# A change to a kernel

A Trainium2 kernel in raw Bass. Each change is traced through the code before it is run; then its result is given, and at the end why.

## The inputs

From the reference program:

~~~python
kernel_name = 'mk_seq_preln_d1_jaxref_r8_eccf03'
_drawn_inputs = setup_inputs
def setup_inputs(seed: int=0):
    np.random.seed(seed)
    _w = jnp.asarray
    def _L0_attn_setup():
        import jax, jax.numpy as jnp
        import numpy as np
        BATCH, SEQ, HIDDEN = (2, 512, 512)
        HEADS, HEAD_DIM, BLOCK = (32, 128, 32)
        LAYER_IDX, N_LAYERS = (1, 32)
        EPS = 1e-05
        def _decays():
            base = 1.0 / 2.0 ** (8.0 / HEADS)
            exponent = jnp.arange(HEADS, dtype=jnp.float32) + 1.0
            factor = 1.0 - LAYER_IDX / (N_LAYERS - 1 + 1e-05) + 1e-05
            slope = (base ** exponent * factor)[:, None, None]
            r = jnp.arange(BLOCK, dtype=jnp.float32) + 1.0
            q_decay = jnp.exp(-slope * r[:, None])
            k_decay = jnp.exp(-slope * (BLOCK - r)[:, None])
            diff = r[:, None] - r[None, :]
            diag = slope[None] * diff[None, None]
            diag = jnp.where(diag >= 0, -diag, -jnp.inf)
            diag_decay = jnp.exp(diag)
            block_decay = jnp.exp(-slope * BLOCK)
            return (q_decay, k_decay, diag_decay, block_decay)
        key = jax.random.key(seed)
        ks = jax.random.split(key, 5)
        s = 0.02
        return {'hidden_states': jax.random.normal(ks[0], (BATCH, SEQ, HIDDEN), jnp.float32), 'qkv_w': jax.random.normal(ks[1], (3 * HEADS * HEAD_DIM, HIDDEN), jnp.float32) * s, 'out_w': jax.random.normal(ks[2], (HIDDEN, HEADS * HEAD_DIM), jnp.float32) * s, 'gate_w': jax.random.normal(ks[3], (HEADS * HEAD_DIM, HIDDEN), jnp.float32) * s, 'norm_w': jnp.ones((HEADS * HEAD_DIM,), jnp.float32)}
    _L0_attn_in = _L0_attn_setup()
    def _L0_ffn_setup():
        import jax, jax.numpy as jnp
        import numpy as np
        TOP_K = 2
        key = jax.random.key(seed)
        k0, k1, k2 = jax.random.split(key, 3)
        B, S, D, H, E = (4, 256, 512, 512, 8)
        sc = 1.0 / np.sqrt(D).astype(np.float32)
        x = jax.random.normal(k0, (B, S, D), dtype=jnp.float32)
        W_gate = jax.random.normal(k1, (D, E), dtype=jnp.float32) * sc
        b_gate = jnp.zeros((E,), dtype=jnp.float32)
        W_e = jax.random.normal(k2, (E, D, H), dtype=jnp.float32) * sc
        b_e = jnp.zeros((E, H), dtype=jnp.float32)
        return {'x': x, 'W_gate': W_gate, 'b_gate': b_gate, 'W_e': W_e, 'b_e': b_e}
    _L0_ffn_in = _L0_ffn_setup()
    _d = {'L0_attn_hidden_states': _L0_attn_in['hidden_states'], 'L0_attn_qkv_w': _L0_attn_in['qkv_w'], 'L0_attn_out_w': _L0_attn_in['out_w'], 'L0_attn_gate_w': _L0_attn_in['gate_w'], 'L0_attn_norm_w': _L0_attn_in['norm_w'], 'L0_ffn_W_gate': _L0_ffn_in['W_gate'], 'L0_ffn_b_gate': _L0_ffn_in['b_gate'], 'L0_ffn_W_e': _L0_ffn_in['W_e'], 'L0_ffn_b_e': _L0_ffn_in['b_e']}
    _x0 = _d['L0_attn_hidden_states']
    _d['L0_attn_hidden_states'] = jax.random.normal(jax.random.fold_in(jax.random.key(seed), 1), (1, 1024, 512), dtype=_x0.dtype)
    del _x0
    return _d
def setup_inputs(seed=0):
    import zlib
    import numpy as np
    out = dict(_drawn_inputs(seed))
    spreads = {'L0_attn_norm_w': (1.0, 0.2), 'L0_ffn_b_gate': (0.0, 0.1), 'L0_ffn_b_e': (0.0, 0.1)}
    factors = {}
    for name, (base, spread) in spreads.items():
        noise = np.random.default_rng([zlib.crc32(name.encode()), seed]).standard_normal(out[name].shape)
        drawn = base * np.exp(spread * noise) if base else spread * noise
        out[name] = jnp.asarray(drawn.astype(out[name].dtype))
    for name, factor in factors.items():
        out[name] = (out[name] * factor).astype(out[name].dtype)
    return out
~~~

## The kernel

This version passes the check below. Parts that the changes do not touch are left out, as marked.

~~~python
from contextlib import ExitStack
import numpy as np
import concourse.bass as bass
from concourse import mybir
from concourse.alu_op_type import AluOpType as ALU
F32 = mybir.dt.float32
F32R = mybir.dt.float32r
BF16 = mybir.dt.bfloat16
I32 = mybir.dt.int32
ACT = mybir.ActivationFunctionType
AX_X = mybir.AxisListType.X
P = 128
TOKENS, HID = 1024, 512
HEADS, HD = 32, 128
EXPERTS, TOP_K = 8, 2
EPS = 1e-5
TILES = TOKENS // P
HC = HID // P
HALF = TOKENS // 2
WCOLS = 3 * HD + 2 * HD
V0 = 3 * HD
BANKS = 6
ORDER = [("q", 0), ("k", 0), ("q", 1), ("k", 1), ("g", 0), ("g", 1)]
BY_HALF = [("q", 0), ("k", 0), ("g", 0), ("q", 1), ("k", 1), ("g", 1)]
COL = {"q": 0, "k": HD, "g": 2 * HD}
PIECES = BANKS * HC // TILES
MASK, QD, KD, BD, NW = 0, HD, 2 * HD, 2 * HD + 1, 2 * HD + 2
CCOLS = 2 * HD + 3
KVN = TILES - 1
G2 = 2
LAST = HEADS + 1
FIRST = 4
ROW = HID + 4
IDC = HID
SLOT_TILES = (TOP_K * TOKENS + EXPERTS * (P - 1)) // P
# ... lines 36 to 41 stand in the diff
FULL = KTH + TOP_K
SLOT = FULL + EXPERTS
ENDS = SLOT + SLOT_TILES
BASE = ENDS + EXPERTS * EXPERTS
IDS = BASE + EXPERTS
SPARE = IDS + TILES
TURNS = 3
LEAD = SPARE + TURNS
LEADS = (SLOT_TILES + TURNS - 1) // TURNS * TURNS
UPPER = LEAD + LEADS
RCOLS = UPPER + P
LANE = TURNS * P
class Phase:
    def __init__(self, base, reg=None):
        self.base, self.reg, self.half = base, reg, base % 2
    def times(self, n, plus=0):
        c = n * self.base + plus
        return c if self.reg is None else self.reg * (2 * n) + c
    def pair(self, n, plus=0):
# ... lines 61 to 70 left out
def layer(nc, x, weights, experts, head_consts, w_gate, b_gate, b_exp, route_consts, out):
    with ExitStack() as ctx:
        def sb(name, shape, dt=F32):
            return ctx.enter_context(nc.sbuf_tensor(name, shape, dt))
        def here():
            return (nc.sbuf_base + 31) // 32 * 32
        def over(name, shape, place, dt=F32):
            return nc.alloc_sbuf_tensor_at(name, shape, dt, offset=place)
        def psum(name):
            return ctx.enter_context(nc.psum_tensor(name, [P, 512], F32))
        def sem(name):
            return ctx.enter_context(nc.semaphore(name))
        early = here()
        xh = sb("xh", [P, HC, TOKENS], F32R)
        xl = sb("xl", [P, HC, TOKENS], F32R)
        wh1, wl1 = (sb(n, [P, HC, WCOLS], F32R) for n in ("wh1", "wl1"))
        qT0, kT0, gT0, qdT0 = (sb(n, [P, TOKENS]) for n in ("qT0", "kT0", "gT0", "qdT0"))
        raw0 = sb("raw0", [P, HC, WCOLS])
        raw1 = sb("raw1", [P, HC, WCOLS])
        at_last = here() - 8 * HD
        qT1, kT1, gT1, qdT1 = (sb(n, [P, TOKENS]) for n in ("qT1", "kT1", "gT1", "qdT1"))
        v = sb("v", [P, TILES, 2 * HD])
        wh0, wl0 = (sb(n, [P, HC, WCOLS], F32R) for n in ("wh0", "wl0"))
        gh = [sb(f"gh{j}", [P, TOKENS], F32R) for j in range(2)]
        gl0 = sb("gl0", [P, TOKENS], F32R)
        at_gl = here()
        gl1 = sb("gl1", [P, TOKENS], F32R)
        gl = [gl0, gl1]
        raw, wh, wl = [raw0, raw1], [wh0, wh1], [wl0, wl1]
        qT, kT, gT, qdT = [qT0, qT1], [kT0, kT1], [gT0, gT1], [qdT0, qdT1]
# ... lines 101 to 106 stand in the diff
        kv = [sb(f"kv{j}", [P, HD]) for j in range(2)]
        at_sq = here()
        sq = [sb(f"sq{j}", [P, HALF]) for j in range(2)]
        at_gt = here()
        gt = [sb(f"gt{j}", [P, HALF]) for j in range(2)]
        at_sqacc = here()
        sqacc = sb("sqacc", [P, TOKENS])
        ident = sb("ident", [P, P])
        ones = sb("ones", [P, 2])
        stats = sb("stats", [P, TILES, 6])
        mv = sb("mv", [P, TILES, 2])
        var = sb("var", [P, TILES])
        root = sb("root", [P, TILES])
        inv = sb("inv", [P, TILES])
        tmp = sb("tmp", [P, TILES])
# ... lines 122 to 127 stand in the diff
        at_piece_hi = here()
        piece_hi = sb("piece_hi", [P, HID], F32R)
        piece_lo = over("piece_lo", [P, HID], at_piece, F32R)
        wg = sb("wg", [P, HC, EXPERTS])
        bg = sb("bg", [P, EXPERTS])
        rc = sb("rc", [P, RCOLS])
        upper = sb("upper", [P, P], BF16)
        every = sb("every", [P, P], BF16)
        base = sb("base", [P, EXPERTS], BF16)
        sel = sb("sel", [P, TILES, EXPERTS], BF16)
        lg = sb("lg", [P, 2, EXPERTS])
        more = over("more", [P, 2, EXPERTS, EXPERTS], at_piece)
        rank = sb("rank", [P, 2, EXPERTS])
        pick = sb("pick", [P, 2, TOP_K, EXPERTS])
        slots = sb("slots", [P, TILES, TOP_K], I32)
        full = sb("full", [P, EXPERTS, EXPERTS])
        count = sb("count", [P, EXPERTS])
        ends = sb("ends", [P, EXPERTS])
        past = over("past", [P, SLOT_TILES, EXPERTS], at_gt)
        which = sb("which", [P, SLOT_TILES])
        start = sb("start", [P, SLOT_TILES])
        slot_expert = sb("slot_expert", [P, SLOT_TILES], I32)
# ... lines 150 to 155 stand in the diff
        be = over("be", [P, EXPERTS, HID], early)
        we = over("we", [P, EXPERTS, 2, HC * HID], early + 4 * EXPERTS * HID, F32R)
        kv_last = [over(f"kv_last{j}", [P, HD], at_last + 4 * HD * j) for j in range(2)]
        xT = [over("xT0", [P, HC, P], at_sq), over("xT1", [P, HC, P], at_gt)]
# ... lines 160 to 166 stand in the diff
        ps_vo = psum("ps_vo")
        ps_t = psum("ps_t")
        ps_s = psum("ps_s")
        ps_kv = psum("ps_kv")
        ps_o = [psum(f"ps_o{j}") for j in range(2)]
        ps_out = [ps_vo, ps_proj[0], ps_proj[1], ps_kv]
        ps_x = [ps_o[0], ps_o[1], ps_kv, ps_s]
        ps_lg = [ps_proj[1], ps_proj[1], ps_proj[1], ps_vo]
        slots_at = nc.dram_tensor("slots_at", (DUMMY + DUMMIES, P, ROW), F32).ap()
        pieces_at = [nc.dram_tensor(n, (HEADS, P, HID), F32).ap() for n in ("pieces_hi", "pieces_lo")]
        slot_rows = slots_at.rearrange("n p c -> (n p) c")
        lanes = nc.dram_tensor("lanes", (LANE + TOP_K * TOKENS, HID), F32).ap()
        x_in = [sem(f"x_in{t}") for t in range(TILES)]
        raw_in = [sem(f"raw_in{j}") for j in range(2)]
        cst_in = [sem(f"cst_in{j}") for j in range(2)]
        small_in = sem("small_in")
        blank_made = sem("blank_made")
        ids_made = sem("ids_made")
# ... lines 185 to 225 left out
        x2_ready = sem("x2_ready")
        norm_ready = sem("norm_ready")
        rs_ready = sem("rs_ready")
        rms_done = sem("rms_done")
        bits_ready = sem("bits_ready")
        xT_ready = sem("xT_ready")
        logit_done = sem("logit_done")
        sel_ready = sem("sel_ready")
        place_done = sem("place_done")
        slot_ready = sem("slot_ready")
        scattered = sem("scattered")
        total_done = sem("total_done")
        plan_ready = sem("plan_ready")
        rows_in = [sem(f"rows_in{j}") for j in range(AHEAD)]
        gt_turned = sem("gt_turned")
        gxh_ready = sem("gxh_ready")
        gxl_ready = sem("gxl_ready")
        f_done = sem("f_done")
        z_ready = sem("z_ready")
        relu_ready = sem("relu_ready")
# ... lines 246 to 251 stand in the diff
        sum_ready = sem("sum_ready")
        step = sem("step")
        block = ctx.enter_context(nc.Block())
        G1 = TILES // 2
        GROUPS = TILES // G2
        GA, GB = HEADS - 2, HEADS - 1
        OLD = (HEADS // 2 - 2) * TILES
        PAIRED = OLD + TILES
        SEQ = [(h, s) for k in range(2) for h in (GA, GB) for s in range(k * G1, (k + 1) * G1)]
        SEQ_KV = [(h, s) for h, s in SEQ if s < KVN]
        PRE = 2
        LATE = 6
        ps_y = [ps_proj[0], ps_proj[1], ps_proj[0], ps_proj[1], ps_vo, ps_proj[0], ps_t, ps_kv]
        def chunk(h, s):
            return TILES * GA + SEQ.index((h, s))
        def chunk_kv(h, s):
            return KVN * GA + SEQ_KV.index((h, s))
        def half(h, k):
# ... lines 270 to 275 left out
        def _(sp):
# ... lines 277 to 282 left out
            sp.dma_start(bg[:, :], b_gate.broadcast_to([P, EXPERTS])).then_inc(small_in, 16)
# ... lines 284 to 286 left out
            for k in range(DUMMIES):
                sp.dma_start(slots_at[DUMMY + k], blank[:, :]).then_inc(blanked, 16)
            def phase(g):
                attend, project, goes_out, before = g.flags()
                j = g.half
                if project:
# ... lines 293 to 300 left out
                    for k in range(2):
                        sp.dma_start(slots_at[g.times(2, k)], blank[:, :]).then_inc(blanked, 16)
# ... lines 303 to 311 left out
            phase(Phase(GA))
            phase(Phase(GB))
            def weight(k, e):
                return we[:, e, k, :].bitcast(F32).rearrange("p (c h) -> p c h", c=HC), pieces_at[k][HC * e:HC * (e + 1)].rearrange("c p h -> p c h")
            def expert(e):
                for k in range(2):
                    sp.dma_start(*weight(k, e)).then_inc(we_in[e], 16)
            sp.wait_ge(proj_done, BANKS * HEADS)
            sp.wait_ge(piece_sent, 32 * HEADS)
            sp.dma_start(be[:, :, :].rearrange("p e h -> p (e h)"),
                         b_exp.broadcast_to([P, EXPERTS * HID])).then_inc(be_in, 16)
            expert(0)
            sp.wait_ge(y_done, PAIRED)
            expert(1)
            sp.wait_ge(o_done, half(GA, 1) + 1)
            sp.wait_ge(gt_ready, half(GA, 1) + 1)
            expert(2)
            expert(3)
            sp.wait_ge(o_done, 2 * HEADS)
# ... lines 331 to 344 stand in the diff
                expert(e)
            for n in range(AHEAD, SLOT_TILES):
                if n == AHEAD + 5:
                    for e in range(LATE, EXPERTS):
                        sp.wait_ge(we_in[e], 32)
                        sp.sem_inc(at_hand, 1)
                at = nc.sync.value_load(slot_tile[0:1, n:n + 1], min_val=0, max_val=DUMMY + DUMMIES - 1)
                sp.wait_ge(gt_turned, n - AHEAD + 1)
                sp.wait_ge(goes_ready, n - AHEAD + 1)
                sp.dma_start(rows[n % AHEAD][:, :], slots_at[at]).then_inc(rows_in[n % AHEAD], 16)
            sp.wait_ge(order_ready, 2)
            firsts = [nc.sync.value_load(first_lane[0:1, j:j + 1], min_val=16 * 2, max_val=16 * landed(SLOT_TILES - 1))
                      for j in range(TURNS)]
            for j in range(TURNS):
                sp.wait_ge(f_added[j], firsts[j])
            for k in range(2):
                sp.dma_start(given[0][:, k * G1:(k + 1) * G1, :],
                             lanes[LANE + TOKENS + k * HALF:LANE + TOKENS + (k + 1) * HALF, :].rearrange(
                                 "(t p) h -> p t h", p=P)).then_inc(first_in, 16)
            for n in range(SLOT_TILES - TURNS, SLOT_TILES):
# ... lines 365 to 372 left out
        def _(pool):
            nc.gpsimd.memset(ident[:, :], 0.0).then_inc(ident_made, 1)
            pool.wait_ge(ident_made, 1)
            nc.gpsimd.affine_select(out=ident[:, :], in_=ident[:, :], compare_op=ALU.not_equal, fill=1.0,
# ... lines 377 to 379 left out
            nc.gpsimd.memset(blank[:, :], 0.0).then_inc(blank_made, 1)
            for c in range(HC):
                pool.wait_ge(w_hi[0], c + 1)
                nc.gpsimd.tensor_tensor(wl[0][:, c, :], raw[0][:, c, :], wh[0][:, c, :].bitcast(F32),
                                        ALU.subtract).then_inc(w_lo[0], 1)
# ... lines 385 to 393 left out
            def add_squares(g, head, k):
# ... lines 395 to 397 left out
                nc.gpsimd.tensor_tensor(sqacc[:, cols], sqacc[:, cols], sq[k][:, :], ALU.add).then_inc(sq_added, 1)
            def phase(g):
# ... lines 400 to 403 left out
                if project:
                    pool.wait_ge(cst_in[j], g.pair(16, 16))
                    for k in range(2):
                        pool.wait_ge(proj_ready, g.times(BANKS, 2 * k + 1))
                        cols = slice(k * HALF, (k + 1) * HALF)
                        nc.gpsimd.tensor_tensor(
                            qdT[j][:, cols].rearrange("p (c i) -> p c i", i=P),
                            qT[j][:, cols].rearrange("p (c i) -> p c i", i=P),
                            cst[j][:, QD:QD + P].unsqueeze(1).broadcast_to([P, HALF // P, P]),
                            ALU.mult).then_inc(qd_ready, 1)
                if attend:
                    add_squares(g, -1, 0)
                if project:
                    pool.wait_ge(piece_hi_ready, g.times(1, 1))
                    nc.gpsimd.tensor_tensor(piece_lo[:, :], piece[:, :], piece_hi[:, :].bitcast(F32),
                                            ALU.subtract).then_inc(piece_lo_ready, 1)
# ... lines 420 to 425 left out
            def last_squares(h, k):
# ... lines 427 to 429 left out
                nc.gpsimd.tensor_tensor(sqacc[:, cols], sqacc[:, cols], sq[k][:, :], ALU.add).then_inc(sq_added, 1)
            def last_decayed(k):
                pool.wait_ge(proj_ready, bank("q", k))
                cols = slice(k * HALF, (k + 1) * HALF)
                nc.gpsimd.tensor_tensor(
                    qdT[1][:, cols].rearrange("p (c i) -> p c i", i=P),
                    qT[1][:, cols].rearrange("p (c i) -> p c i", i=P),
                    cst[1][:, QD:QD + P].unsqueeze(1).broadcast_to([P, HALF // P, P]),
                    ALU.mult).then_inc(qd_ready, 1)
            last_squares(GA - 1, 1)
            pool.wait_ge(cst_in[1], 16 * HEADS // 2)
            last_decayed(0)
            pool.wait_ge(piece_hi_ready, HEADS)
            nc.gpsimd.tensor_tensor(piece_lo[:, :], piece[:, :], piece_hi[:, :].bitcast(F32),
                                    ALU.subtract).then_inc(piece_lo_ready, 1)
            last_squares(GA, 0)
            last_decayed(1)
            last_squares(GB, 0)
            last_squares(GA, 1)
# ... lines 449 to 454 stand in the diff
                for k in range(TOP_K):
# ... lines 456 to 461 stand in the diff
                pool.wait_ge(goes_ready, n + 1)
                pool.wait_ge(relu_ready, n + 1)
                nc.gpsimd.indirect_dma_start(
                    lanes, bass.IndirectOffsetOnAxis(ap=goes_to[:, n:n + 1], axis=0),
                    relu[n % 4][:, :], None).then_inc(f_added[n % TURNS], 16)
            for n in range(SLOT_TILES):
                give_rows(n)
        @block.scalar
        def _(act):
            def roots(cols, count):
                act.wait_ge(var_ready, count)
                nc.scalar.activation(root[:, cols], var[:, cols], ACT.Sqrt).then_inc(root_ready, 1)
            def x_hi(n):
                t = n % TILES
                act.wait_ge(xt_done, n + 1)
                nc.scalar.activation(xh[:, :, t * P:(t + 1) * P],
                                     ps_x[n % G1][:, :].rearrange("p (c i) -> p c i", i=P),
                                     ACT.Copy).then_inc(xh_ready, 1)
            def w_hi_chunk(j, c, cols=WCOLS):
                nc.scalar.activation(wh[j][:, c, 0:cols], raw[j][:, c, 0:cols], ACT.Copy).then_inc(w_hi[j], 1)
            def phase(g):
# ... lines 483 to 494 left out
                for s in range(TILES):
                    if attend:
                        if s == 0:
                            act.wait_ge(cst_in[prev], g.pair(16, 16 * j))
                        if s < KVN:
                            act.wait_ge(t_done, g.times(KVN, s + 1 - KVN))
                            nc.scalar.activation(kn_sb[:, :], ps_t[:, 0:HD], ACT.Copy,
# ... lines 502 to 520 left out
                    if project:
                        for b, (what, th) in enumerate(ORDER):
# ... lines 523 to 536 left out
                    if s % 2 == 0:
                        if s == 0:
# ... lines 539 to 541 left out
                            elif before:
# ... lines 543 to 565 left out
            def keys(h, s):
# ... lines 567 to 569 left out
                nc.scalar.activation(kn_sb[:, :], ps_t[:, 0:HD], ACT.Copy,
# ... lines 571 to 592 left out
            def x2_norm(m):
                act.wait_ge(norm_ready, m + 1)
                for t in range(m * G2, (m + 1) * G2):
                    nc.scalar.activation(yacc[:, t, 0:HID], xs[:, t, :], ACT.Identity, bias=negm[:, t:t + 1],
# ... lines 597 to 664 left out
            def weigh(n):
# ... lines 666 to 668 left out
                nc.scalar.activation(relu[n % 4][:, :], z[n % 2][:, :], ACT.Relu,
                                     scale=1.0 / TOP_K).then_inc(relu_ready, 1)
            gathered_hi(0)
            for n in range(SLOT_TILES):
                if n + 1 < SLOT_TILES:
# ... lines 674 to 676 left out
            weigh(SLOT_TILES - 1)
        @block.vector
        def _(dve):
            links = [0]
            def link(ins):
                links[0] += 1
                ins.then_inc(step, 1)
                dve.wait_ge(step, links[0])
            def inverse_root(cols, count, dst, times=1.0):
                dve.wait_ge(root_ready, count)
                link(nc.vector.reciprocal(inv[:, cols], root[:, cols]))
                link(nc.vector.tensor_tensor(tmp[:, cols], inv[:, cols], inv[:, cols], ALU.mult))
                link(nc.vector.scalar_tensor_tensor(tmp[:, cols], tmp[:, cols], -0.5 * times, var[:, cols],
                                                    ALU.mult, ALU.mult))
                return nc.vector.scalar_tensor_tensor(dst[:, cols], tmp[:, cols], 1.5 * times, inv[:, cols],
                                                      ALU.add, ALU.mult)
            def norm_stats(t):
                link(nc.vector.bn_stats(stats[:, t, :], xs[:, t, :]))
                link(nc.vector.bn_aggr(mv[:, t, :], stats[:, t, :]))
            def variances(cols):
                nc.vector.tensor_scalar(var[:, cols], mv[:, cols, 1], EPS, None, ALU.add).then_inc(var_ready, 1)
            def normalise(cols, count):
                link(inverse_root(cols, count, rstd))
                for t in range(cols.start, cols.stop):
                    nc.vector.tensor_scalar(yacc[:, t, 0:HID], xs[:, t, :], mv[:, t, 0:1], rstd[:, t:t + 1],
                                            ALU.subtract, ALU.mult).then_inc(xn_ready, 1)
            def x_lo(n):
# ... lines 704 to 706 left out
                nc.vector.tensor_tensor(xl[:, :, cols], ps_x[n % G1][:, :].rearrange("p (c i) -> p c i", i=P),
                                        xh[:, :, cols].bitcast(F32), ALU.subtract).then_inc(xl_ready, 1)
            def w_lo_chunk(j, c, count, cols=WCOLS):
                dve.wait_ge(w_hi[j], count)
                nc.vector.tensor_tensor(wl[j][:, c, 0:cols], raw[j][:, c, 0:cols],
                                        wh[j][:, c, 0:cols].bitcast(F32), ALU.subtract).then_inc(w_lo[j], 1)
            def phase(g):
# ... lines 714 to 716 left out
                def gated(head, k):
# ... lines 718 to 720 left out
                    nc.vector.scalar_tensor_tensor(gt[k][:, :], gT[m][:, k * HALF:(k + 1) * HALF], 1.0,
                                                   ps_o[k][:, :], ALU.add, ALU.mult).then_inc(gt_ready, 1)
                def gated_lo(head, k):
# ... lines 724 to 726 left out
                    nc.vector.scalar_tensor_tensor(gl[m][:, cols], gt[k][:, :], cst[m][:, NW:NW + 1],
                                                   gh[m][:, cols].bitcast(F32),
                                                   ALU.mult, ALU.subtract).then_inc(gl_ready, 1)
                def add_y(t):
# ... lines 731 to 733 left out
                    nc.vector.tensor_tensor(yacc[:, t, 0:HID], yacc[:, t, 0:HID], ps_vo[:, :], ALU.add).then_inc(y_added, 1)
                for s in range(TILES):
                    if attend:
# ... lines 737 to 739 left out
                        nc.vector.tensor_tensor(pm_sb[:, :], ps_s[:, 0:P], cst[prev][:, MASK:MASK + P],
                                                ALU.mult).then_inc(pm_ready, 1)
# ... lines 742 to 751 left out
                    if attend and s < KVN:
# ... lines 753 to 755 left out
                        else:
                            dve.wait_ge(kv_ready, g.times(KVN, s - KVN))
                            nc.vector.scalar_tensor_tensor(kv[(s + 1) % 2][:, :], kv[s % 2][:, :],
                                                           cst[prev][:, BD:BD + 1], ps_kv[:, 0:HD],
                                                           ALU.mult, ALU.add).then_inc(kv_ready, 1)
# ... lines 761 to 788 left out
            def weighted(h, s):
# ... lines 790 to 792 left out
                nc.vector.tensor_tensor(pm_sb[:, :], ps_s[:, 0:P], cst[h - GA][:, MASK:MASK + P],
                                        ALU.mult).then_inc(pm_ready, 1)
            def state(h, s):
# ... lines 796 to 799 left out
                else:
                    dve.wait_ge(kv_ready, chunk_kv(h, s - 1) + 1)
                    nc.vector.scalar_tensor_tensor(held[(s + 1) % 2][:, :], held[s % 2][:, :],
                                                   cst[h - GA][:, BD:BD + 1], ps_kv[:, 0:HD],
                                                   ALU.mult, ALU.add).then_inc(kv_ready, 1)
            def last_gated(h, k):
# ... lines 806 to 808 left out
                nc.vector.scalar_tensor_tensor(gt[k][:, :], gT[m][:, k * HALF:(k + 1) * HALF], 1.0,
                                               ps_o[k][:, :], ALU.add, ALU.mult).then_inc(gt_ready, 1)
            def last_gated_lo(h, k):
# ... lines 812 to 814 left out
                nc.vector.scalar_tensor_tensor(gl[m][:, cols], gt[k][:, :], cst[m][:, NW:NW + 1],
                                               gh[m][:, cols].bitcast(F32),
                                               ALU.mult, ALU.subtract).then_inc(gl_ready, 1)
            def add_old(t):
                dve.wait_ge(y_done, OLD + t + 1)
                nc.vector.tensor_tensor(yacc[:, t, 0:HID], yacc[:, t, 0:HID], ps_vo[:, :], ALU.add).then_inc(y_added, 1)
            def rms(k):
                cols = slice(k * G1, (k + 1) * G1)
                dve.wait_ge(rms_done, k + 1)
                nc.vector.tensor_scalar(var[:, cols], ps_o[k][:, 0:2 * G1:2], 1.0 / (HEADS * HD), EPS,
                                        ALU.mult, ALU.add).then_inc(var_ready, 1)
                inverse_root(cols, PRE + 1 + 3 * k, rs, 0.5).then_inc(rs_ready, 1)
            def add_new(t):
                dve.wait_ge(y_last, t + 1)
                nc.vector.tensor_tensor(yacc[:, t, 0:HID], yacc[:, t, 0:HID], ps_y[t][:, :], ALU.add).then_inc(y_taken, 1)
            def x2(t):
                dve.wait_ge(rs_ready, t // G1 + 1)
                if t < G1:
                    dve.wait_ge(y_taken, t + 1)
                    total = yacc[:, t, 0:HID]
# ... lines 835 to 837 left out
                nc.vector.scalar_tensor_tensor(xs[:, t, :], total, rs[:, t:t + 1], xs[:, t, :],
                                               ALU.mult, ALU.add).then_inc(x2_ready, 1)
                dve.wait_ge(x2_ready, t + 1)
# ... lines 841 to 843 left out
            def group_norm(m):
                cols = slice(m * G2, (m + 1) * G2)
                link(inverse_root(cols, PRE + 2 + m + (m >= 2), rstd))
                nc.vector.scalar_tensor_tensor(negm[:, cols], mv[:, cols, 0], -1.0, rstd[:, cols],
                                               ALU.mult, ALU.mult).then_inc(norm_ready, 1)
            def choose(m):
# ... lines 850 to 853 left out
                link(nc.vector.tensor_tensor(lg[:, :, :], ps_lg[m][:, 0:G2 * EXPERTS].rearrange("p (t e) -> p t e", t=G2),
                                             bg[:, :].unsqueeze(1).broadcast_to([P, G2, EXPERTS]), ALU.add))
                other = lg[:, :, :].unsqueeze(2).broadcast_to(grid)
                own = lg[:, :, :].unsqueeze(3).broadcast_to(grid)
                lower = rc[:, TRI:TRI + EXPERTS * EXPERTS].rearrange("p (a b) -> p a b", a=EXPERTS)
                link(nc.vector.tensor_tensor(more[:, :, :, :], other, own, ALU.subtract))
                link(nc.vector.tensor_tensor(more[:, :, :, :], more[:, :, :, :],
                                             lower.unsqueeze(1).broadcast_to(grid), ALU.is_ge))
                link(nc.vector.tensor_reduce(rank[:, :, :], more[:, :, :, :], AX_X, ALU.add))
                nc.vector.tensor_scalar(sel[:, m * G2:(m + 1) * G2, :], rank[:, :, :], TOP_K - 0.5, None,
                                        ALU.is_lt).then_inc(sel_ready, 1)
                pairs = [P, G2, TOP_K, EXPERTS]
                kth = rc[:, KTH:KTH + TOP_K].unsqueeze(1).unsqueeze(3).broadcast_to(pairs)
                link(nc.vector.tensor_tensor(pick[:, :, :, :], rank[:, :, :].unsqueeze(2).broadcast_to(pairs), kth,
                                             ALU.is_equal))
            def place(m):
                pairs = [P, G2, TOP_K, EXPERTS]
                dve.wait_ge(place_done, G2 * (m + 1))
                spot = ps_s[:, 0:G2 * EXPERTS].rearrange("p (t e) -> p t e", t=G2).unsqueeze(2).broadcast_to(pairs)
                link(nc.vector.tensor_tensor(pick[:, :, :, :], pick[:, :, :, :], spot, ALU.mult))
                with nc.allow_low_precision(reason="sums of one whole number below 2 ** 13 and zeros"):
                    nc.vector.tensor_reduce(slots[:, m * G2:(m + 1) * G2, :], pick[:, :, :, :], AX_X,
                                            ALU.add).then_inc(slot_ready, 1)
                dve.wait_ge(slot_ready, 2 * m + 1)
                dve.wait_ge(ids_made, 1)
                nc.vector.tensor_tensor(yacc[:, m * G2:(m + 1) * G2, IDC + 1], slots[:, m * G2:(m + 1) * G2, 0],
                                        slots[:, m * G2:(m + 1) * G2, 1], ALU.max).then_inc(slot_ready, 1)
            def plan():
                grid = [P, EXPERTS, EXPERTS]
                dve.wait_ge(total_done, 1)
                link(nc.vector.tensor_tensor(full[:, :, :], ps_proj[0][:, 0:EXPERTS].unsqueeze(2).broadcast_to(grid),
                                             rc[:, FULL:FULL + EXPERTS].unsqueeze(1).broadcast_to(grid), ALU.is_gt))
                link(nc.vector.tensor_reduce(count[:, :], full[:, :, :], AX_X, ALU.add))
# ... lines 887 to 907 stand in the diff
                                            ALU.add).then_inc(order_ready, 1)
            def gathered_lo(n):
                dve.wait_ge(gxh_ready, n + 1)
                if n >= 2:
                    dve.wait_ge(f_done, n - 1)
                nc.vector.tensor_tensor(gxl[n % 2][:, :, :], ps_o[n % 2][:, :].rearrange("p (c i) -> p c i", i=P),
                                        gxh[n % 2][:, :, :].bitcast(F32), ALU.subtract).then_inc(gxl_ready, 1)
                if n == 0:
                    dve.wait_ge(order_ready, 2)
                link(nc.vector.tensor_scalar(lower[:, n:n + 1], rows[n % AHEAD][:, IDC + 1:IDC + 2], edge[:, n:n + 1],
                                             float(TOKENS), ALU.is_ge, ALU.mult))
                nc.vector.scalar_tensor_tensor(goes_to[:, n:n + 1], rows[n % AHEAD][:, IDC:IDC + 1],
                                               rc[:, SPARE + n % TURNS:SPARE + n % TURNS + 1],
                                               lower[:, n:n + 1], ALU.max, ALU.add).then_inc(goes_ready, 1)
            def add_bias(n):
                e = nc.vector.value_load(slot_expert[0:1, n:n + 1], min_val=0, max_val=EXPERTS - 1)
                dve.wait_ge(f_done, n + 1)
                if n >= 2:
                    dve.wait_ge(relu_ready, n - 1)
                nc.vector.tensor_tensor(z[n % 2][:, :], ps_out[n % 4][:, :], be[:, e, :], ALU.add).then_inc(z_ready, 1)
# ... lines 928 to 949 left out
            nc.vector.tensor_tensor(wl[0][:, :, V0:], raw[0][:, :, V0:], wh[0][:, :, V0:].bitcast(F32),
                                    ALU.subtract).then_inc(w_lo[0], 1)
# ... lines 952 to 988 left out
            weighted(GB, 7)
            last_gated(GB, 1)
            last_gated_lo(GB, 1)
            choose(0)
            rms(1)
            x2(4)
            place(0)
            x2(5)
            group_var(2)
            x2(6)
            group_norm(2)
            choose(1)
            x2(7)
            group_var(3)
            place(1)
            group_norm(3)
            choose(2)
            place(2)
# ... lines 1007 to 1013 stand in the diff
                if n >= 1:
                    add_bias(n - 1)
                if n + 1 < SLOT_TILES:
                    gathered_lo(n + 1)
            add_bias(SLOT_TILES - 1)
            dve.wait_ge(first_in, 2 * 16)
            for t in range(TILES):
                nc.vector.tensor_tensor(xs[:, t, :], xs[:, t, :], given[0][:, t, :], ALU.add).then_inc(first_added, 1)
            for t in range(TILES):
                dve.wait_ge(first_added, t + 1)
                dve.wait_ge(second_in[t], 16)
                nc.vector.tensor_tensor(xs[:, t, :], xs[:, t, :], given[1][:, t, :], ALU.add).then_inc(sum_ready, 1)
        @block.tensor
        def _(pe):
            def three(ps, stat, mov, first, last):
                nc.tensor.matmul(ps, stat[0], mov[1], start=first, stop=False)
                nc.tensor.matmul(ps, stat[0], mov[0], start=False, stop=False)
                return nc.tensor.matmul(ps, stat[1], mov[0], start=False, stop=last)
            def transpose_x(n):
# ... lines 1033 to 1036 left out
                for c in range(HC):
                    last = nc.tensor.transpose(ps_x[n % G1][:, c * P:(c + 1) * P],
                                               yacc[:, t, c * P:(c + 1) * P], ident[:, :])
                last.then_inc(xt_done, 1)
            def phase(g):
# ... lines 1042 to 1044 left out
                def scores(s):
                    cols = slice(s * P, (s + 1) * P)
                    if s < KVN:
                        need(pe, kn_ready, g.times(KVN, s - KVN))
                        nc.tensor.transpose(ps_t[:, 0:HD], kT[prev][:, cols], ident[:, :]).then_inc(t_done, 1)
# ... lines 1050 to 1133 left out
            def scores(h, s):
# ... lines 1135 to 1138 left out
                if s < KVN:
                    pe.wait_ge(kn_ready, chunk_kv(h, s))
                    nc.tensor.transpose(ps_t[:, 0:HD], kT[j][:, cols], ident[:, :]).then_inc(t_done, 1)
# ... lines 1142 to 1196 left out
            def base_tile(t):
# ... lines 1198 to 1205 left out
                nc.tensor.matmul(ps_y[t][:, :], ident[:, :], yacc[:, t, 0:HID], start=True, stop=False)
# ... lines 1207 to 1226 left out
            def turn_x2(t):
# ... lines 1228 to 1230 left out
                elif t == G1 + 1:
# ... lines 1232 to 1234 left out
                for c in range(HC):
                    last = nc.tensor.transpose(ps_o[t % 2 if t >= G1 else 0][:, c * P:(c + 1) * P],
                                               yacc[:, t, c * P:(c + 1) * P], ident[:, :])
                last.then_inc(xt_done, 1)
            def logits(t):
# ... lines 1240 to 1246 left out
                if t == 6:
                    pe.wait_ge(x2_ready, 5)
# ... lines 1249 to 1252 left out
                last.then_inc(logit_done, 1)
            def place(t):
                m = t // G2
                if t == 0:
                    pe.wait_ge(bits_ready, 3)
                    pe.wait_ge(pm_ready, TILES * HEADS)
                if m >= 1:
                    pe.wait_ge(slot_ready, 2 * m)
                pe.wait_ge(sel_ready, m + 1)
                spot = ps_s[:, t % G2 * EXPERTS:(t % G2 + 1) * EXPERTS]
                nc.tensor.matmul(spot, every[:, :], base[:, :], start=True, stop=False)
                for u in range(t):
                    nc.tensor.matmul(spot, every[:, :], sel[:, u, :], start=False, stop=False)
                nc.tensor.matmul(spot, upper[:, :], sel[:, t, :], start=False, stop=True).then_inc(place_done, 1)
            def totals():
                pe.wait_ge(sel_ready, GROUPS)
                pe.wait_ge(x2_ready, 6)
                for u in range(TILES):
# ... lines 1271 to 1280 stand in the diff
                    pe.wait_ge(gxl_ready, n - 1)
                else:
                    pe.wait_ge(xT_ready, TILES)
                for c in range(HC):
                    last = nc.tensor.transpose(ps_o[n % 2][:, c * P:(c + 1) * P],
                                               rows[n % AHEAD][:, c * P:(c + 1) * P], ident[:, :])
                last.then_inc(gt_turned, 1)
            def expert_tile(n):
                e = nc.tensor.value_load(slot_expert[0:1, n:n + 1], min_val=0, max_val=EXPERTS - 1)
                if n == 0:
                    pe.wait_ge(x2_ready, TILES)
                    pe.wait_ge(sel_ready, GROUPS)
                pe.wait_ge(at_hand, e + 1)
                if n >= 4:
                    pe.wait_ge(z_ready, n - 3)
                pe.wait_ge(gxl_ready, n + 1)
                for c in range(HC):
                    cols = slice(c * HID, (c + 1) * HID)
# ... lines 1299 to 1339 left out
            turn_x2(1)
            attended(GB, 7)
            logits(0)
            logits(1)
            base_tile(6)
            rms(1)
            new_tile(4)
            place(0)
            place(1)
            turn_x2(2)
            new_tile(5)
            turn_x2(3)
            base_tile(7)
            new_tile(6)
            logits(2)
            logits(3)
            new_tile(7)
            turn_x2(4)
# ... lines 1358 to 1379 stand in the diff
                    turn_rows(n + 1)
                expert_tile(n)
def head_constants():
    layer_idx, n_layers = 1, 32
    base = 1.0 / 2.0 ** (8.0 / HEADS)
    factor = 1.0 - layer_idx / (n_layers - 1 + 1e-05) + 1e-05
    slope = (base ** (np.arange(HEADS) + 1.0) * factor)[:, None, None]
    r = np.arange(P) + 1.0
    diff = r[None, :] - r[:, None]
    mask = np.where(diff >= 0, np.exp(-slope * np.maximum(diff, 0)), 0.0)
    qd = np.broadcast_to(np.exp(-slope * r), (HEADS, P, P))
    kd = np.exp(-slope * (P - r)[:, None])
    bd = np.broadcast_to(np.exp(-slope * P), (HEADS, P, 1))
    return np.concatenate([mask, qd, kd, bd], axis=2).astype(np.float32)
def landed(n):
    return n // TURNS + 1
def route_constants():
    c = np.zeros((P, RCOLS), np.float32)
    c[:, TRI:KTH] = np.where(np.tril(np.ones((EXPERTS, EXPERTS)), -1) > 0, 0.0,
                             np.finfo(np.float32).tiny).reshape(-1)
    c[:, KTH:FULL] = np.arange(TOP_K)
    c[:, FULL:SLOT] = P * np.arange(EXPERTS)
    c[:, SLOT:ENDS] = np.arange(SLOT_TILES)
    c[:, ENDS:BASE] = np.tril(np.ones((EXPERTS, EXPERTS))).reshape(-1)
    c[0, BASE:IDS] = AREA * np.arange(EXPERTS)
# ... lines 1405 to 1407 left out
    c[:, LEAD:UPPER] = np.where(np.arange(LEADS) < SLOT_TILES, np.arange(LEADS), 2 * SLOT_TILES)
    c[:, UPPER:] = np.triu(np.ones((P, P)), 1)
    return c
def kernel(**inputs):
    import concourse.bacc as bacc
    from concourse.bass_utils import run_bass_kernel_spmd
    a = {k.split("_", 1)[1]: np.asarray(val) for k, val in inputs.items()}
    x = np.ascontiguousarray(a["attn_hidden_states"]).reshape(TOKENS, HID)
    def transposed(w):
        return w.T.reshape(HC, P, -1).transpose(1, 0, 2)
    qkv = a["attn_qkv_w"].reshape(HEADS, 3, HD, HID)
    gate = a["attn_gate_w"].reshape(HEADS, HD, HID)
# ... lines 1420 to 1434 left out
    experts = a["ffn_W_e"].reshape(EXPERTS * HC, P, HID)
# ... lines 1436 to 1438 left out
    arrays = {
        "x": x, "weights": weights, "experts": experts, "head_consts": consts,
        "w_gate": w_gate, "b_gate": a["ffn_b_gate"].reshape(1, EXPERTS),
        "b_exp": a["ffn_b_e"].reshape(1, EXPERTS * HID),
# ... lines 1443 to 1447 left out
    out = nc.dram_tensor("out", (TOKENS, HID), F32, kind="ExternalOutput").ap()
    layer(nc, *aps, out)
    r = run_bass_kernel_spmd(nc, [arrays], core_ids=[0])
    return r.results[0]["out"].reshape(1, TOKENS, HID)
~~~

## The check

Each version is built for the chip and then run in the instruction-level simulator with its race detector on. The run must end, and the outputs must be finite and agree with the reference within bounds. A version can fail by a data race, a semaphore race, a deadlock, NaN or inf, wrong values, a read of memory that it has not written, or a refusal by the build. The simulator fills memory that was never written with NaN and refuses most reads of bytes that still belong to an earlier tile.

## Change 1, to the kernel above

~~~diff
--- before.py
+++ after.py
@@ -36,6 +36,7 @@
 AREA = TOKENS
 DUMMY = EXPERTS * AREA // P
 AHEAD = 7
+EMPTY = 3
 DUMMIES = SLOT_TILES - TOP_K * TOKENS // P
 TRI = 0
 KTH = TRI + EXPERTS * EXPERTS
@@ -101,6 +102,7 @@
         xs = sb("xs", [P, TILES, HID])
         at_rows = here()
         yacc = sb("yacc", [P, TILES, ROW])
+        at_cst = here()
         cst = [sb(f"cst{j}", [P, CCOLS]) for j in range(2)]
         kn_sb = sb("kn", [P, HD])
         pm_sb = sb("pm", [P, P])
@@ -122,6 +124,7 @@
         rstd = sb("rstd", [P, TILES])
         rs = sb("rs", [P, TILES])
         negm = sb("negm", [P, TILES])
+        at_blank = here()
         blank = sb("blank", [P, ROW])
         at_piece = here()
         piece = sb("piece", [P, HID])
@@ -150,6 +153,10 @@
         slot_tile = sb("slot_tile", [P, SLOT_TILES], I32)
         leads = sb("leads", [P, LEADS])
         first_lane = sb("first_lane", [P, TURNS], I32)
+        shifted = sb("shifted", [P, EXPERTS])
+        unused = sb("unused", [P, SLOT_TILES])
+        place_of = sb("place_of", [P, SLOT_TILES])
+        needs_rows = sb("needs_rows", [P, EMPTY], I32)
         edge = sb("edge", [P, SLOT_TILES])
         lower = sb("lower", [P, SLOT_TILES])
         goes_to = sb("goes_to", [P, SLOT_TILES], I32)
@@ -160,7 +167,8 @@
         gxh = [over("gxh0", [P, HC, P], at_gl, F32R), over("gxh1", [P, HC, P], at_piece_hi, F32R)]
         gxl = [over("gxl0", [P, HC, P], at_gl + 4 * HC * P, F32R), over("gxl1", [P, HC, P], at_piece, F32R)]
         given = [over(f"given{k}", [P, TILES, HID], early + 4 * EXPERTS * HID + 4 * k * TILES * HID) for k in range(TOP_K)]
-        rows = [over(f"rows{j}", [P, ROW], at_rows + 4 * (HID + 8) * j) for j in range(AHEAD)]
+        rows = [over(f"rows{j}", [P, ROW], place) for j, place in enumerate(
+            [at_cst, at_cst + 4 * ROW, at_blank] + [at_rows + 4 * (HID + 8) * k for k in range(AHEAD - EMPTY)])]
         z = gt
         relu = sq + [over(f"relu{j}", [P, HID], at_sqacc + 4 * HID * j) for j in range(2)]
         ps_proj = [psum(f"ps_proj{j}") for j in range(2)]
@@ -246,6 +254,8 @@
         f_added = [sem(f"f_added{j}") for j in range(3)]
         order_ready = sem("order_ready")
         goes_ready = sem("goes_ready")
+        unused_ready = sem("unused_ready")
+        rows_there = sem("rows_there")
         first_in = sem("first_in")
         first_added = sem("first_added")
         second_in = [sem(f"second_in{t}") for t in range(TILES)]
@@ -331,14 +341,18 @@
             sp.wait_ge(gt_ready, 2 * HEADS)
             for e in range(4, LATE):
                 expert(e)
-            sp.wait_ge(plan_ready, 2)
+            sp.wait_ge(plan_ready, 3)
             places = [nc.sync.value_load(slot_tile[0:1, n:n + 1], min_val=0, max_val=DUMMY + DUMMIES - 1)
                       for n in range(AHEAD)]
             for e in range(LATE):
                 sp.wait_ge(we_in[e], 32)
                 sp.sem_inc(at_hand, 1)
-            sp.wait_ge(scattered, 16 * TILES * TOP_K)
             for n in range(AHEAD):
+                if n < EMPTY:
+                    there = nc.sync.value_load(needs_rows[0:1, n:n + 1], min_val=1, max_val=2)
+                    sp.wait_ge(rows_there, there)
+                elif n == EMPTY:
+                    sp.wait_ge(rows_there, 2)
                 sp.dma_start(rows[n][:, :], slots_at[places[n]]).then_inc(rows_in[n], 16)
             sp.wait_ge(y_last, TILES)
             for e in range(LATE, EXPERTS):
@@ -449,6 +463,7 @@
             last_squares(GB, 1)
             pool.wait_ge(ids_made, 1)
             pool.wait_ge(blanked, 16 * (DUMMY + DUMMIES))
+            pool.sem_inc(rows_there, 1)
             for t in range(TILES):
                 pool.wait_ge(xn_ready, TILES + t + 1)
                 pool.wait_ge(slot_ready, 2 * (t // G2 + 1))
@@ -456,6 +471,8 @@
                     nc.gpsimd.indirect_dma_start(
                         slot_rows, bass.IndirectOffsetOnAxis(ap=slots[:, t, k:k + 1], axis=0),
                         yacc[:, t, :], None).then_inc(scattered, 16)
+            pool.wait_ge(scattered, 16 * TILES * TOP_K)
+            pool.sem_inc(rows_there, 1)
             def give_rows(n):
                 if n >= TURNS:
                     pool.wait_ge(f_added[n % TURNS], 16 * landed(n - TURNS))
@@ -887,21 +904,31 @@
                 upto = rc[:, ENDS:ENDS + EXPERTS * EXPERTS].rearrange("p (a b) -> p a b", a=EXPERTS)
                 link(nc.vector.tensor_tensor(full[:, :, :], upto, count[:, :].unsqueeze(1).broadcast_to(grid), ALU.mult))
                 link(nc.vector.tensor_reduce(ends[:, :], full[:, :, :], AX_X, ALU.add))
+                link(nc.vector.tensor_scalar(shifted[:, :], ends[:, :], ends[:, EXPERTS - 1:], float(SLOT_TILES),
+                                             ALU.subtract, ALU.add))
                 wide = [P, SLOT_TILES, EXPERTS]
                 numbers = rc[:, SLOT:SLOT + SLOT_TILES]
-                link(nc.vector.tensor_tensor(past[:, :, :], ends[:, :].unsqueeze(1).broadcast_to(wide),
+                nc.vector.tensor_scalar(unused[:, :], numbers, ends[:, EXPERTS - 1:], float(SLOT_TILES),
+                                        ALU.add, ALU.is_lt).then_inc(unused_ready, 1)
+                link(nc.vector.tensor_tensor(past[:, :, :], shifted[:, :].unsqueeze(1).broadcast_to(wide),
                                              numbers.unsqueeze(2).broadcast_to(wide), ALU.is_le))
                 link(nc.vector.tensor_reduce(which[:, :], past[:, :, :], AX_X, ALU.add))
-                nc.vector.tensor_scalar(slot_expert[:, :], which[:, :], float(EXPERTS - 1), None,
-                                        ALU.min).then_inc(plan_ready, 1)
+                nc.vector.tensor_copy(slot_expert[:, :], which[:, :]).then_inc(plan_ready, 1)
                 link(nc.vector.tensor_tensor(past[:, :, :], past[:, :, :], count[:, :].unsqueeze(1).broadcast_to(wide), ALU.mult))
                 link(nc.vector.tensor_reduce(start[:, :], past[:, :, :], AX_X, ALU.add))
-                link(nc.vector.scalar_tensor_tensor(which[:, :], which[:, :], float(AREA // P), numbers, ALU.mult, ALU.add))
+                dve.wait_ge(unused_ready, 1)
+                nc.vector.tensor_scalar(needs_rows[:, :], unused[:, 0:EMPTY], -1.0, 2.0, ALU.mult, ALU.add).then_inc(plan_ready, 1)
+                link(nc.vector.tensor_scalar(place_of[:, :], numbers, ends[:, EXPERTS - 1:], -float(SLOT_TILES),
+                                             ALU.add, ALU.add))
+                link(nc.vector.scalar_tensor_tensor(place_of[:, :], unused[:, :], float(DUMMY + DUMMIES), place_of[:, :],
+                                                    ALU.mult, ALU.add))
+                link(nc.vector.scalar_tensor_tensor(which[:, :], which[:, :], float(AREA // P), place_of[:, :],
+                                                    ALU.mult, ALU.add))
                 nc.vector.tensor_tensor(slot_tile[:, :], which[:, :], start[:, :], ALU.subtract).then_inc(plan_ready, 1)
                 nc.vector.tensor_scalar(edge[:, :], slot_expert[:, :], float(AREA), float(AREA),
                                         ALU.mult, ALU.add).then_inc(order_ready, 1)
                 link(nc.vector.tensor_tensor(leads[:, :], rc[:, LEAD:LEAD + LEADS],
-                                             ends[:, EXPERTS - 2:EXPERTS - 1].broadcast_to([P, LEADS]), ALU.is_lt))
+                                             shifted[:, EXPERTS - 2:EXPERTS - 1].broadcast_to([P, LEADS]), ALU.is_lt))
                 link(nc.vector.tensor_scalar(leads[:, :], leads[:, :], 16.0, None, ALU.mult))
                 with nc.allow_low_precision(reason="sums of whole numbers below 2 ** 8"):
                     nc.vector.tensor_reduce(first_lane[:, :], leads[:, :].rearrange("p (a j) -> p j a", j=TURNS), AX_X,
@@ -1007,7 +1034,7 @@
             choose(3)
             place(3)
             plan()
-            dve.wait_ge(plan_ready, 2)
+            dve.wait_ge(plan_ready, 3)
             dve.wait_ge(be_in, 16)
             gathered_lo(0)
             for n in range(SLOT_TILES):
@@ -1271,10 +1298,6 @@
                     last = nc.tensor.matmul(ps_proj[0][:, 0:EXPERTS], every[:, :], sel[:, u, :],
                                             start=u == 0, stop=u == TILES - 1)
                 last.then_inc(total_done, 1)
-            def keep_warm(n):
-                pe.wait_ge(x2_ready, 7)
-                for _ in range(n):
-                    nc.tensor.matmul(ps_t[:, :], ident[:, :], blank[:, 0:HID], start=True, stop=True)
             def turn_rows(n):
                 pe.wait_ge(rows_in[n % AHEAD], 16 * (n // AHEAD + 1))
                 if n >= 2:
@@ -1358,22 +1381,18 @@
             turn_x2(5)
             place(2)
             place(3)
-            keep_warm(1)
             logits(4)
             logits(5)
             turn_x2(6)
             turn_x2(7)
-            keep_warm(1)
             place(4)
             place(5)
             logits(6)
             logits(7)
-            keep_warm(1)
             place(6)
             place(7)
             totals()
-            keep_warm(9)
-            pe.wait_ge(plan_ready, 2)
+            pe.wait_ge(plan_ready, 3)
             turn_rows(0)
             for n in range(SLOT_TILES):
                 if n + 1 < SLOT_TILES:
~~~

### Trace

1. The hunks in order.
- `EMPTY = 3`.
- `at_cst` and `at_blank` mark the places of `cst` and `blank`.
- New tiles: `shifted`, `unused`, `place_of`, `needs_rows`.
- `rows[0..2]` move onto cst/kn/pm/kv and `blank`; `rows[3..6]` go to the start of `yacc`.
- New semaphores `unused_ready`, `rows_there`.
- SP: `plan_ready` 3, a register wait on `rows_there`, the `scattered` wait gone.
- Pool: two `sem_inc` on `rows_there`, and the `scattered` wait.
- DVE `plan()`: unused slots go first; `leads` uses `shifted`; the later wait is 3.
- PE: `keep_warm` and its calls removed; wait 3.

2. Space. Bytes per partition, starts rounded to 32:
- xh, xl 32768; wh1, wl1 20480; q/k/g/qd 0 16384; raw 20480; q/k/g/qd 1 16384; v 8192; wh0, wl0 20480; gh, gl 16384. Running total 151552.
- xs 16384, yacc 16512, cst 2112, kn/pm 1024, kv 1024, sq/gt/sqacc 12288: 200896.
- ident through negm 1024, blank 2080, piece and piece_hi 4096, wg/bg 160: 208256.
- rc is 332 columns, 1344; upper through slots 992; full/count/ends 320; five 96-byte tiles 480; first_lane 32: 211424.
- New tiles 32+96+96+32 = 256; edge, lower, goes_to 288: 211968.

The Trainium skill's SBUF page gives about 208 KiB usable, 212992. About 1 KiB remains, so it fits on these figures.

3. Do the new `rows` places stay inside dead tiles? ROW is 516, 2064 bytes. `rows[0]` covers 0..2064 from `at_cst`, and `rows[1]` covers 2064..4128. cst (2112), kn, pm and the two kv tiles (2048) end at 4160, where sq begins. `rows[2]` covers exactly `blank`; piece starts at 2080. `rows[3..6]` cover 4 * 2080 = 8320 bytes of yacc's 16512. The offset 2064 is not a multiple of 32, unlike the old stride of 2080, but it is a multiple of 4, the element size, which is the alignment rule the SBUF page states. No overlap with `relu` or `xT`.

4. Who still reads cst, kn, pm and kv when SP loads `rows[0]`? SP has already waited for `o_done` and `gt_ready` at 2 * HEADS and now waits `plan_ready` 3. The attended matmuls (pm, kv, qdT) stand behind `o_done`. kn feeds the state whose `kv_ready` precedes the last outputs. The mask reads are on DVE, the NW reads on DVE and ScalarE; `last_gated_lo(GB, 1)`, which waits for `gh_ready`, precedes `plan()` in a FIFO queue, and the last y tiles consume gl before `y_last`, `x2`, `choose` and `totals`. The QD reads by Pool feed the same outputs. Every reader lies upstream of `plan_ready`.

5. Who still reads `blank`? The SP DMAs into slots: 2 per head * 32 = 64, plus 7 dummies, 71. Pool waits `blanked` at `16 * (DUMMY + DUMMIES)`, DUMMY = 8192/128 = 64, so 71, and only then does `pool.sem_inc(rows_there, 1)`. The other reader was `keep_warm`, which is removed. Any `rows[2]` load has waited for at least 1. Closed.

6. Planning. SLOT_TILES = 3064 // 128 = 23, DUMMIES = 7. Let T be `ends[7]`, 16..23, and U = 23 - T. `unused[n]` is n + T < 23, so n < U. `shifted` = ends - T + 23 = ends + U. `past` = shifted <= n.
- For n < U no shifted value is <= n, so `which` is 0, even if expert 0 is empty.
- For n >= U it counts experts with ends <= n - U; `shifted[7]` = 23 is never <= 22, so `which` is at most 7 and dropping the `min` is sound.
- `place_of` = n - U, plus 71 where unused. Example U = 3: n = 0,1,2 give 68,69,70; n = 3 gives 0. For U = 7, n = 0 gives 64. All lie in the dummies 64..70, within max_val 70.
- Used: 8 * which + (n - U) - start, the old formula in the shifted index.

7. DVE dependencies. `shifted` is linked before `past`. `unused` increments `unused_ready`, waited before `needs_rows` and before the place update. Both `place_of` writes are linked, and so is `which` before `slot_tile`. The in-place update uses one identical pattern. A [P,1] fp32 pointer with an immediate is legal by the VectorE page. Three increments of `plan_ready`: slot_expert, needs_rows, slot_tile; all three printed waits ask for 3. Any reader in omitted lines cannot be checked.

8. May a load with `there` = 1 meet the scatters? `needs_rows` = 2 - unused, in 1..2. With 1 the tile is a dummy, 64..70, written only by the blank DMAs, which are landed. Scatter rows of real slots stay below row 8192, tile 64. With 2, Pool has seen `scattered` at 256 (8 * 2 * 16). At n = 3 SP waits for 2 before overwriting yacc, so scatter sources are safe. Would a checker treat an indirect write as touching the whole tensor? The passing code reads `lanes` after `firsts` while later scatters to it may be in flight, so addresses must already be told apart.

9. Is `rows_there` a semaphore race? Both increments come from Pool in order, the second only after 256. The thresholds 1 and 2 each have one meaning. Deadlock? Scatters need `xn_ready` and `slot_ready`, which DVE and ACT supply before `plan()`. `give_rows` needs `goes_ready`, hence rows, so the added Pool wait blocks nothing upstream.

10. `leads` and `given[0]`. `first_lane` counts n < shifted[6] by n % 3, including unused slots. The bounds still hold: at most 8, 8, 7, so 128; the lower count only grows by U. Only experts 0..6 can be a lower choice, so all the lower rows have landed. `given[0]` overwrites `we[:, 0]`; the unused slots that use expert 0 are now first and inside the awaited set. A blank row has 0 in IDC+1, below edge 1024, so it goes to the spare lane of its turn, and scatters of one turn are serialized by `f_added`.

11. `at_hand`: experts 6 and 7 are released at n = 12, needing `gt_turned` and `goes_ready` 5. Leading unused slots move those experts later, so the wait is easier than before.

12. Removed `keep_warm` carried `pe.wait_ge(x2_ready, 7)`. What leaned on it? It guarded ps_t (tile 6), which no printed later instruction writes. `totals` into ps_proj[0] has its own `x2_ready` 6; logits at 6 into ps_vo has 5; `expert_tile(0)` waits TILES before reusing ps_kv; `turn_rows(0)` waits `xT_ready` TILES. Waits of `logits(4)` are partly left out, but x2(6) precedes `choose(1)` on DVE, so the removed wait never ordered that bank's reader.

13. Forecast: a pass. The riskiest new access is the early load of `rows[0]` onto cst and of slots while scatters run. It is closed by `plan_ready` 3, by `needs_rows` selecting 1 only for dummy tiles, and by the `blanked` wait before the first `sem_inc`. What remains is the tight space and the omitted lines.

Verdict before the run: it passes the check (chance of passing: 84 in 100).

### Result

The version was refused by the build.

~~~text
AssertionError: SBUF tensor rows1_65 offset=203024 not aligned to 32
  line 1468, in kernel: layer(nc, *aps, out)
  line 170, in layer: rows = [over(f"rows{j}", [P, ROW], place) for j, place in enumerate(
  line 79, in over: return nc.alloc_sbuf_tensor_at(name, shape, dt, offset=place)
~~~

## Trying a fix

The build refuses `rows1_65` at offset 203024 because `alloc_sbuf_tensor_at` demands a multiple of 32. That tile is `rows[1]`, placed at `at_cst + 4 * ROW`. `ROW` is 516, so the addend is 2064, or 64.5 times 32. `at_cst` is 203024 - 2064 = 200960, an exact multiple, so the new addend alone sets the fault off. Step 3 saw 2064 but applied only the element-size rule. A repair needs an aligned start that leaves `rows[0]` its 2064 bytes and ends before `sq`. The stride `4 * (HID + 8)` = 2080 gives 203040; the tile then covers 2080 to 4144, below `at_sq` at 4160. The entries on `at_rows` already use that stride, and `at_blank` comes from `here()`, which rounds to 32, so no other entry slips.

~~~diff
--- before.py
+++ after.py
@@ -169,5 +169,5 @@
         given = [over(f"given{k}", [P, TILES, HID], early + 4 * EXPERTS * HID + 4 * k * TILES * HID) for k in range(TOP_K)]
         rows = [over(f"rows{j}", [P, ROW], place) for j, place in enumerate(
-            [at_cst, at_cst + 4 * ROW, at_blank] + [at_rows + 4 * (HID + 8) * k for k in range(AHEAD - EMPTY)])]
+            [at_cst, at_cst + 4 * (HID + 8), at_blank] + [at_rows + 4 * (HID + 8) * k for k in range(AHEAD - EMPTY)])]
         z = gt
         relu = sq + [over(f"relu{j}", [P, HID], at_sqacc + 4 * HID * j) for j in range(2)]
~~~

Offset 203040 is 6345 times 32, so the refusal should go. The tile moves up 16 bytes within cst, kn, pm and kv, all dead once `plan_ready` reaches 3, and keeps 16 bytes clear of `sq`. No space is added. The build stopped before any synchronisation was tested, so a fault in the register wait on `rows_there`, or an unseen late reader in omitted lines, could still show. A pass is the likelier outcome. Chance of passing: 80 in 100.

The patched version passed the check.

The run confirms that the build accepts the new start of `rows[1]` and that the whole change passes the check in the simulator; the patched version was not run on a chip. The patch cures the fault for the check and gives up nothing: no wait is touched, and `rows[1]` moves up 16 bytes over the same tiles as before. That no late reader of those tiles remains rests partly on left-out lines. The register wait on `rows_there` and the removal of `keep_warm` passed only together with the rest, so neither is proven alone.

## Why change 1 failed

The deciding rule comes from the message: the allocator behind `over` takes an SBUF tensor only at an offset that is a multiple of 32. Before the change, every `rows` tile started at `at_rows`, which `here()` rounds up to such a multiple, plus a multiple of `4 * (HID + 8)`, which is 65 * 32. That padded stride kept all seven tiles aligned, although `ROW` itself is shorter.

On a chip. The build refuses this version, so no program exists and nothing reaches a chip.

The trace in hindsight. Step 3 went wrong. It computed the right fact, "The offset 2064 is not a multiple of 32, unlike the old stride of 2080", and then closed it with "it is a multiple of 4, the element size, which is the alignment rule the SBUF page states". That page's rule concerns the start addresses of operands. It was assumed, without a check, to be the allocator's only rule as well.

The printed code pointed the other way. `(nc.sbuf_base + 31) // 32 * 32` rounds each place taken with `here()` to 32, and the old `rows` stride was `HID + 8` although `ROW` is `HID + 4`, a padding of 16 bytes that a 32-byte rule would explain and the element-size rule does not.

Step 8 rested partly on what the passing code does with `lanes`, a weak close, though the patched version shows no fault there.

To carry over. When a change places an SBUF tensor at a hand-computed offset, reduce each offset modulo 32, because the allocator, called as `over` calls it, refuses any other start even where the element-size rule for operands is met. A stride padded beyond the row size in the old code is a sign of such a rule.
